# A change to a kernel

A Trainium2 kernel in raw Bass. Each change is traced through the code before it is run; then its result is given, and at the end why.

## The inputs

From the reference program:

~~~python
kernel_name = 'mk_dlrm_tower_d1_rec_r8_782db6'
~~~

The reference program's inputs, by name, type and shape:

~~~text
dense_ctx: float32 [2048, 16]
ids: int32 [2048, 32]
tbl_0: float32 [125000, 64]
tbl_1: float32 [1000, 64]
tbl_2: float32 [1000, 64]
tbl_3: float32 [1250, 64]
tbl_4: float32 [12500, 64]
tbl_5: float32 [1000, 64]
tbl_6: float32 [1250, 64]
tbl_7: float32 [12500, 64]
tbl_8: float32 [1250, 64]
tbl_9: float32 [1000, 64]
tbl_10: float32 [12500, 64]
tbl_11: float32 [1250, 64]
tbl_12: float32 [125000, 64]
tbl_13: float32 [125000, 64]
tbl_14: float32 [12500, 64]
tbl_15: float32 [12500, 64]
tbl_16: float32 [1000, 64]
tbl_17: float32 [12500, 64]
tbl_18: float32 [1000, 64]
tbl_19: float32 [1250, 64]
tbl_20: float32 [1000, 64]
tbl_21: float32 [12500, 64]
tbl_22: float32 [12500, 64]
tbl_23: float32 [1250, 64]
tbl_24: float32 [1000, 64]
tbl_25: float32 [1250, 64]
tbl_26: float32 [1000, 64]
tbl_27: float32 [1000, 64]
tbl_28: float32 [1000, 64]
tbl_29: float32 [1250, 64]
tbl_30: float32 [1000, 64]
tbl_31: float32 [1250, 64]
W_top1: float32 [544, 512]
b_top1: float32 [512]
W_top2: float32 [512, 256]
b_top2: float32 [256]
W_top3: float32 [256, 1]
L0_rec_kernels: float32 [496, 64, 64]
~~~

## The kernel

This version passes the check below.

~~~python
from contextlib import ExitStack
import concourse.bass as bass
from concourse import mybir
B, F, D = 2048, 32, 64
DENSE, H1, H2 = 16, 512, 256
P = 128
NQ = 8
QB = B // NQ
TILES = QB // P
STAGES = F // 2
GATHERS = 2 * TILES
GR = STAGES
XR = 2 * STAGES
IN_FLIGHT = 4
PR = 8
BR = 3
MR = 3
COLS = 4
def pair_index(i, j):
    return i * F - i * (i + 1) // 2 + j - i - 1
TURNED = [(1, 0), (1, 1), (1, 2), (2, 0), (2, 1), (2, 2), (3, 10), (3, 11)]
NT = len(TURNED) * TILES
EVEN = []
_rest = []
for _a in range(STAGES):
    for _m in range(_a):
        if (_a // COLS, _m) not in TURNED:
            _rest.append((_a, _a, _m, _m))
        if len(_rest) == 2:
            EVEN.append(sorted(_rest, key=lambda e: e[2]))
            _rest = []
    if _a % COLS == COLS - 1:
        EVEN.append([(_b - 1, _b, _b - 1, _b) for _b in (_a - 2, _a)])
NE = len(EVEN)
GROUP = 4
NG = NE // GROUP
NS = NE + NT
FIRST = [min(s for s, e in enumerate(EVEN) if any(a in d for d in e)) for a in range(STAGES)]
TURNED_AFTER = [8 + 49 * _i // 20 for _i in range(NT)]
STEPS = []
for _s in range(NE):
    STEPS.append(("even", _s))
    STEPS += [("turned", _i) for _i, _at in enumerate(TURNED_AFTER) if _at == _s]
STEP_OF = {e: s for s, e in enumerate(STEPS)}
K_AT = {}
_n = 0
for _what, _i in STEPS:
    if _what == "even":
        K_AT[_what, _i] = _n
        _n += 2
    elif _i % TILES == 0:
        K_AT[_what, _i // TILES] = _n
        _n += COLS
NK = _n
LAST_TURNED = {c: max(STEP_OF["turned", i] for i in range(NT) if TURNED[i // TILES][0] == c) for c, _ in TURNED}
QUADS_OF_BLOCK = 16
GROUPS_OF_BLOCK = QUADS_OF_BLOCK // GROUP
NB = NG // GROUPS_OF_BLOCK
ZTURNED, ZSHORT = NB, NB + 1
NZ = NB + 2
SUM_ROWS = F
ZLAST = SUM_ROWS + DENSE
K_LOADS = [4, 4, 8] + [16] * 7
K_OF = [n for n, size in enumerate(K_LOADS) for _ in range(size)]
STAGES_AT_ONCE = [1] + [2] * (NQ - 1)
STAGE_AHEAD_OF = [38, 42, 46, NE + 2, NE + 6, NE + 10, NE + 18, NE + 26]
AHEAD, BEHIND = {}, {}
for _a in range(STAGES):
    AHEAD.setdefault((0, max(0, FIRST[_a] - 1)), []).append(("x", 0, _a))
for _q in range(1, NQ):
    for _g, _e in ((1, ("t", 0)), (2, ("h1", 0)), (3, ("h1", 1)), (4, ("h1", 2)), (5, ("h1", 3)),
                   (7, ("h2", 0)), (8, ("h2", 1)), (10, ("y", 0))):
        BEHIND[_q, GROUP * _g + GROUP - 1] = [(_e[0], _q - 1, _e[1])]
    for _a in range(0, STAGES, 2):
        AHEAD.setdefault(divmod(NE * (_q - 1) + STAGE_AHEAD_OF[_a // 2], NE), []).append(("x", _q, _a))
ORDER = [e for q in range(NQ) for s in range(NE) for e in AHEAD.get((q, s), []) + BEHIND.get((q, s), [])] + [("t", NQ - 1, 0)]
PLACE = {e: n for n, e in enumerate(ORDER)}
SUM_BEHIND = (2, 3)
KEEP_Z = {GROUP * (GROUPS_OF_BLOCK * b + 1) - 1: b - 1 for b in range(1, NB)}
KEEP_LAST_Z = GROUP - 1
def dlrm_tower(nc, ids, tables, kmat, dense_t, w1, b1, w2, b2, w3, out):
    fp32, i32 = mybir.dt.float32, mybir.dt.int32
    ALU = mybir.AluOpType
    ACT = mybir.ActivationFunctionType
    AX = mybir.AxisListType
    ctx = ExitStack()
    with ctx:
        def sb(name, shape, dt=fp32):
            return ctx.enter_context(nc.sbuf_tensor(name, shape, dt))
        def pb(name, shape, dt=fp32):
            return ctx.enter_context(nc.psum_tensor(name, shape, dt))
        def sem(name):
            return ctx.enter_context(nc.semaphore(name))
        k_sb = sb("k_sb", [P, NK, P])
        x_t = sb("x_t", [P, XR, QB])
        gathered = sb("gathered", [P, TILES, GR, 2 * D])
        x_half = sb("x_half", [P, 2, D // 2])
        x_fold = sb("x_fold", [P, GR, TILES, 2, D // 4])
        prod = sb("prod", [P, PR, 2, 2 * QB])
        turned = sb("turned", [P, BR, 2, COLS * P])
        z_turned = sb("z_turned", [P, TILES, P])
        z_sb = sb("z_sb", [P, 2, NZ, QB])
        z_nat = sb("z_nat", [P, 2, TILES, SUM_ROWS])
        w1_sb = sb("w1_sb", [P, NZ, H1])
        w2_sb = sb("w2_sb", [P, H1 // P, H2])
        h1_sb = sb("h1_sb", [P, H1 // P, QB])
        h2_sb = sb("h2_sb", [P, H2 // P, QB])
        y_sb = sb("y_sb", [1, QB])
        idx = sb("idx", [P, NQ * STAGES * GATHERS], i32)
        ident = sb("ident", [P, P])
        sel = sb("sel", [P, 62])
        b1_sb = sb("b1_sb", [P, H1 // P])
        b2_sb = sb("b2_sb", [P, H2 // P])
        w3_sb = sb("w3_sb", [P, H2 // P])
        m_ps = pb("m_ps", [P, MR, 2, 512])
        acc = pb("acc", [P, 512])
        tr = pb("tr", [P, 2, 256])
        zeroed = sem("zeroed")
        consts_ready = sem("consts_ready")
        sel_zeroed = sem("sel_zeroed")
        z_zeroed = sem("z_zeroed")
        idx_loaded = sem("idx_loaded")
        k_loaded = [sem(f"k_loaded{n}") for n in range(len(K_LOADS))]
        small_loaded = sem("small_loaded")
        weights_loaded = sem("weights_loaded")
        dense_loaded = [sem(f"dense_loaded{r}") for r in range(2)]
        gather_landed = [sem(f"gather_landed{r}") for r in range(IN_FLIGHT)]
        tr_filled = sem("tr_filled")
        tr_kept = sem("tr_kept")
        step_done = sem("step_done")
        prod_ready = sem("prod_ready")
        reduced = sem("reduced")
        x_halved = sem("x_halved")
        x_folded = sem("x_folded")
        x_summed = sem("x_summed")
        turned_summed = sem("turned_summed")
        z_kept = sem("z_kept")
        h1_summed = sem("h1_summed")
        h1_ready = sem("h1_ready")
        h2_summed = sem("h2_summed")
        h2_ready = sem("h2_ready")
        y_summed = sem("y_summed")
        y_ready = sem("y_ready")
        y_stored = sem("y_stored")
        LAST = NQ - 1
        def place(what, q, n):
            return PLACE[what, q, n] + 1
        def place_of_stage(q, a):
            return place("x", q, a - a % STAGES_AT_ONCE[q])
        def slot(q, a):
            return (q * STAGES + a) % XR
        block = ctx.enter_context(nc.Block())
        @block.gpsimd
        def _(pool):
            nc.gpsimd.memset(ident[:], 0.0).then_inc(zeroed, 1)
            pool.wait_ge(zeroed, 1)
            nc.gpsimd.affine_select(out=ident[:], in_=ident[:], compare_op=ALU.not_equal, fill=1.0,
                                    base=0, pattern=[[-1, P]], channel_multiplier=1).then_inc(consts_ready, 1)
            pool.wait_ge(idx_loaded, 16)
            def halve(k):
                G, n = divmod(k, GATHERS)
                t, f = divmod(n, 2)
                at = gathered[:, t, G % GR, f * D:(f + 1) * D]
                pool.wait_ge(gather_landed[k % IN_FLIGHT], (k // IN_FLIGHT + 1) * 16)
                if k > 1:
                    pool.wait_ge(x_folded, k - 1)
                nc.gpsimd.tensor_tensor(x_half[:, k % 2, :], at[:, 0:D // 2], at[:, D // 2:D], ALU.add).then_inc(x_halved, 1)
            def fold(k):
                G, n = divmod(k, GATHERS)
                t, f = divmod(n, 2)
                pool.wait_ge(x_halved, k + 1)
                if n == 0 and G >= GR:
                    pool.wait_ge(x_summed, G - GR + 1)
                nc.gpsimd.tensor_tensor(x_fold[:, G % GR, t, f, :], x_half[:, k % 2, 0:D // 4],
                                        x_half[:, k % 2, D // 4:D // 2], ALU.add).then_inc(x_folded, 1)
            for k in range(NQ * STAGES * GATHERS):
                G, n = divmod(k, GATHERS)
                q, a = divmod(G, STAGES)
                t, f = divmod(n, 2)
                if k >= IN_FLIGHT:
                    halve(k - IN_FLIGHT)
                if k > IN_FLIGHT:
                    fold(k - IN_FLIGHT - 1)
                if n == 0 and G >= GR:
                    pool.wait_ge(tr_filled, place_of_stage(q - 1, a))
                    pool.wait_ge(x_halved, (G - GR + 1) * GATHERS)
                    if a // COLS in LAST_TURNED:
                        pool.wait_ge(prod_ready, (q - 1) * NS + LAST_TURNED[a // COLS] + 1)
                nc.gpsimd.indirect_dma_start(
                    out=gathered[:, t, G % GR, f * D:(f + 1) * D], out_offset=None, in_=tables[2 * (STAGES - 1 - a) + f],
                    in_offset=bass.IndirectOffsetOnAxis(ap=idx[:, k:k + 1], axis=0),
                ).then_inc(gather_landed[k % IN_FLIGHT], 16)
            for k in range(NQ * STAGES * GATHERS - IN_FLIGHT, NQ * STAGES * GATHERS):
                halve(k)
                fold(k - 1)
            fold(NQ * STAGES * GATHERS - 1)
        @block.sync
        def _(sp):
            sp.dma_start(idx[:], ids).then_inc(idx_loaded, 16)
            at = 0
            for n, size in enumerate(K_LOADS):
                sp.dma_start(k_sb[:, at:at + size, :], kmat[:, at * P:(at + size) * P].rearrange("p (d n) -> p d n", n=P)).then_inc(k_loaded[n], 16)
                at += size
            sp.dma_start(b1_sb[:], b1).then_inc(small_loaded, 16)
            sp.dma_start(b2_sb[:], b2).then_inc(small_loaded, 16)
            sp.dma_start(w3_sb[:], w3).then_inc(small_loaded, 16)
            sp.dma_start(w1_sb[:], w1.rearrange("(k p) n -> p k n", p=P)).then_inc(weights_loaded, 16)
            sp.dma_start(w2_sb[:], w2.rearrange("(k p) n -> p k n", p=P)).then_inc(weights_loaded, 16)
            sp.wait_ge(z_zeroed, 1)
            for q in range(NQ):
                if q >= 2:
                    sp.wait_ge(tr_kept, place("h1", q - 2, H1 // P - 1))
                sp.dma_start(z_sb[SUM_ROWS:ZLAST, q % 2, ZSHORT, :], dense_t[:, q * QB:(q + 1) * QB]).then_inc(dense_loaded[q % 2], 16)
                if q:
                    sp.wait_ge(tr_kept, place("y", q - 1, 0))
                    sp.dma_start(out[:, (q - 1) * QB:q * QB], y_sb[:]).then_inc(y_stored, 16)
            sp.wait_ge(y_ready, 1)
            sp.dma_start(out[:, LAST * QB:NQ * QB], y_sb[:]).then_inc(y_stored, 16)
            sp.wait_ge(y_stored, 16 * NQ)
        @block.scalar
        def _(act):
            def keep_x(q, a):
                act.wait_ge(tr_filled, place("x", q, a))
                n = STAGES_AT_ONCE[q]
                if q >= 2:
                    act.wait_ge(prod_ready, (q - 1) * NS)
                nc.scalar.activation(x_t[:, slot(q, a):slot(q, a) + n, :], tr[:, 0:n, :], ACT.Copy).then_inc(tr_kept, 1)
            def keep_h1(q, n):
                act.wait_ge(tr_filled, place("h1", q, n))
                nc.scalar.activation(h1_sb[:, n, :], tr[:, 0, :], ACT.Relu, bias=b1_sb[:, n:n + 1]).then_inc(tr_kept, 1)
            def keep_h2(q, n):
                act.wait_ge(tr_filled, place("h2", q, n))
                nc.scalar.activation(h2_sb[:, n, :], tr[:, 0, :], ACT.Relu, bias=b2_sb[:, n:n + 1]).then_inc(tr_kept, 1)
            def keep_y(q):
                act.wait_ge(tr_filled, place("y", q, 0))
                if q:
                    act.wait_ge(y_stored, 16 * q)
                nc.scalar.activation(y_sb[:], tr[0:1, 0, :], ACT.Copy).then_inc(tr_kept, 1)
            def keep_sums(q):
                act.wait_ge(tr_filled, place("t", q, 0))
                nc.scalar.activation(z_sb[:, q % 2, ZTURNED, :], tr[:, 0, :], ACT.Copy)
                nc.scalar.activation(z_sb[0:SUM_ROWS, q % 2, ZSHORT, :], tr[0:SUM_ROWS, 1, :], ACT.Copy).then_inc(tr_kept, 1)
            def keep(what, q, n):
                if what == "x":
                    keep_x(q, n)
                elif what == "t":
                    keep_sums(q)
                elif what == "h1":
                    keep_h1(q, n)
                elif what == "h2":
                    keep_h2(q, n)
                else:
                    keep_y(q)
            def keep_z(q, b):
                act.wait_ge(reduced, (q * NE + QUADS_OF_BLOCK * (b + 1)) // 2)
                nc.scalar.activation(z_sb[:, q % 2, b, :], acc[:, 0:QB], ACT.Copy).then_inc(z_kept, 1)
            def sum_turned(q, i, f):
                c, t = divmod(i, TILES)
                act.wait_ge(prod_ready, q * NS + STEP_OF["turned", i] + 1)
                for u in range(2 * COLS):
                    n = 2 * COLS * f + u
                    row = turned[:, (q * NT + i) % BR, f, u * D:(u + 1) * D]
                    last = nc.scalar.activation(row, row, ACT.Copy, accum_out=z_turned[:, t, 16 * c + n:16 * c + n + 1])
                last.then_inc(turned_summed, 1)
            def sums_due(step):
                for f in (1, 0):
                    q, at = divmod(step - SUM_BEHIND[f], NS)
                    if 0 <= q < NQ and STEPS[at][0] == "turned":
                        sum_turned(q, STEPS[at][1], f)
            act.wait_ge(small_loaded, 48)
            for q in range(NQ):
                for s, (kind, n) in enumerate(STEPS):
                    if kind == "even":
                        for what in AHEAD.get((q, n), ()):
                            keep(*what)
                        if n in KEEP_Z:
                            keep_z(q, KEEP_Z[n])
                        if q and n == KEEP_LAST_Z:
                            keep_z(q - 1, NB - 1)
                        for what in BEHIND.get((q, n), ()):
                            keep(*what)
                    sums_due(q * NS + s)
            for step in range(NQ * NS, NQ * NS + max(SUM_BEHIND)):
                sums_due(step)
            keep_z(LAST, NB - 1)
            keep_sums(LAST)
            for n in range(H1 // P):
                act.wait_ge(h1_summed, n + 1)
                nc.scalar.activation(h1_sb[:, n, :], m_ps[:, n // 2, n % 2, 0:QB], ACT.Relu,
                                     bias=b1_sb[:, n:n + 1]).then_inc(h1_ready, 1)
            for n in range(H2 // P):
                act.wait_ge(h2_summed, n + 1)
                nc.scalar.activation(h2_sb[:, n, :], m_ps[:, 2, n, 0:QB], ACT.Relu,
                                     bias=b2_sb[:, n:n + 1]).then_inc(h2_ready, 1)
            act.wait_ge(y_summed, 1)
            act.wait_ge(y_stored, 16 * LAST)
            nc.scalar.activation(y_sb[:], tr[0:1, 0, :], ACT.Copy).then_inc(y_ready, 1)
        @block.vector
        def _(dve):
            nc.vector.memset(sel[:], 0.0).then_inc(sel_zeroed, 1)
            dve.wait_ge(sel_zeroed, 1)
            nc.vector.memset(sel[0:D, 30:31], 1.0).then_inc(consts_ready, 1)
            nc.vector.memset(sel[D:P, 31:32], 1.0).then_inc(consts_ready, 1)
            nc.vector.memset(z_sb[:, :, ZSHORT, :], 0.0).then_inc(z_zeroed, 1)
            def sum_x(q, a):
                G = q * STAGES + a
                dve.wait_ge(x_folded, (G + 1) * GATHERS)
                if q >= 2 and a == 0:
                    dve.wait_ge(tr_filled, place("t", q - 2, 0))
                nc.vector.tensor_reduce(z_nat[:, q % 2, :, 2 * a:2 * a + 2], x_fold[:, G % GR, :, :, :],
                                        axis=AX.X, op=ALU.add).then_inc(x_summed, 1)
            def product(q, e):
                p, r, (one, two) = q * NS + STEP_OF["even", e], q * NE + e, EVEN[e]
                dve.wait_ge(step_done, p + 1)
                if r >= PR:
                    dve.wait_ge(reduced, (r - PR) // 2 + 1)
                m, n = slot(q, one[2]), slot(q, two[2])
                if one[2] != one[3]:
                    other = x_t[:, m:m + 4, :].rearrange("p (e u) n -> p u e n", u=2)
                elif m == n:
                    other = x_t[:, m, :].unsqueeze(1).unsqueeze(1).to_broadcast([P, 2, 2, QB])
                else:
                    other = x_t[:, m:n + 1:n - m, :].unsqueeze(1).to_broadcast([P, 2, 2, QB])
                nc.vector.tensor_tensor(prod[:, r % PR, :, :].rearrange("p u (e n) -> p u e n", e=2),
                                        m_ps[:, p % MR, :, :].rearrange("p u (e n) -> p u e n", e=2),
                                        other, ALU.mult).then_inc(prod_ready, 1)
            def turned_product(q, i):
                c, t = divmod(i, TILES)
                p, r, first = q * NS + STEP_OF["turned", i], q * NT + i, COLS * TURNED[c][0]
                if t == 0:
                    for landed in gather_landed:
                        dve.wait_ge(landed, (q * STAGES + first + COLS) * GATHERS // IN_FLIGHT * 16)
                dve.wait_ge(step_done, p + 1)
                if r >= BR:
                    dve.wait_ge(turned_summed, 2 * (r - BR + 1))
                at = (q * STAGES + first) % GR
                other = gathered[:, t, at:at + COLS, :].rearrange("p c n -> p (c n)").unsqueeze(1).to_broadcast([P, 2, COLS * P])
                nc.vector.tensor_tensor(turned[:, r % BR, :, :], m_ps[:, p % MR, :, :], other, ALU.mult).then_inc(prod_ready, 1)
            for q in range(NQ):
                for kind, n in STEPS:
                    if kind == "turned":
                        turned_product(q, n)
                        continue
                    for what, h, a in AHEAD.get((q, n), ()):
                        if what == "x":
                            for b in range(a, a + STAGES_AT_ONCE[h]):
                                sum_x(h, b)
                    product(q, n)
        @block.tensor
        def _(pe):
            pe.wait_ge(consts_ready, 3)
            def free_tr(what, q, n):
                if PLACE[what, q, n]:
                    pe.wait_ge(tr_kept, PLACE[what, q, n])
            def transpose(q, a):
                G, n = q * STAGES + a, STAGES_AT_ONCE[q]
                for landed in gather_landed:
                    pe.wait_ge(landed, (G + n) * GATHERS // IN_FLIGHT * 16)
                free_tr("x", q, a)
                for c in range(n):
                    for t in range(TILES):
                        last = nc.tensor.transpose(tr[:, c, t * P:(t + 1) * P], gathered[:, t, (G + c) % GR, :], ident[:])
                last.then_inc(tr_filled, 1)
            def sums(q):
                pe.wait_ge(turned_summed, 2 * (q + 1) * NT)
                pe.wait_ge(x_summed, (q + 1) * STAGES)
                for t in range(TILES):
                    nc.tensor.transpose(tr[:, 0, t * P:(t + 1) * P], z_turned[:, t, :], ident[:])
                for t in range(TILES):
                    last = nc.tensor.transpose(tr[0:SUM_ROWS, 1, t * P:(t + 1) * P], z_nat[:, q % 2, t, :], ident[:])
                last.then_inc(tr_filled, 1)
            def layer1(q, n, to, blocks, begin, end):
                for b in blocks:
                    last = nc.tensor.matmul(to, w1_sb[:, b, n * P:(n + 1) * P], z_sb[:, q % 2, b, :],
                                            start=(begin and b == blocks[0]), stop=(end and b == blocks[-1]))
                return last
            def layer2(n, to):
                for c in range(H1 // P):
                    last = nc.tensor.matmul(to, w2_sb[:, c, n * P:(n + 1) * P], h1_sb[:, c, :],
                                            start=(c == 0), stop=(c == H1 // P - 1))
                return last
            def layer3(to):
                for c in range(H2 // P):
                    last = nc.tensor.matmul(to, w3_sb[:, c:c + 1], h2_sb[:, c, :],
                                            start=(c == 0), stop=(c == H2 // P - 1))
                return last
            def fill(what, q, n):
                if what == "x":
                    transpose(q, n)
                    return
                free_tr(what, q, n)
                if what == "t":
                    sums(q)
                elif what == "h1":
                    if n == 0:
                        pe.wait_ge(weights_loaded, 32)
                        pe.wait_ge(z_kept, (q + 1) * NB)
                        pe.wait_ge(dense_loaded[q % 2], 16 * (q // 2 + 1))
                    layer1(q, n, tr[:, 0, :], range(NZ), True, True).then_inc(tr_filled, 1)
                elif what == "h2":
                    pe.wait_ge(tr_kept, place("h1", q, H1 // P - 1))
                    layer2(n, tr[:, 0, :]).then_inc(tr_filled, 1)
                else:
                    pe.wait_ge(tr_kept, place("h2", q, H2 // P - 1))
                    layer3(tr[0:1, 0, :]).then_inc(tr_filled, 1)
            def multiply(q, e):
                p, at = q * NS + STEP_OF["even", e], K_AT["even", e]
                if q == 0:
                    pe.wait_ge(k_loaded[K_OF[at]], 16)
                for a in range(STAGES):
                    if FIRST[a] == e and (a == STAGES - 1 or FIRST[a + 1] != e):
                        pe.wait_ge(tr_kept, place_of_stage(q, a))
                if p >= MR:
                    pe.wait_ge(prod_ready, p - MR + 1)
                for n, (a0, a1, _, _) in enumerate(EVEN[e]):
                    nc.tensor.matmul(m_ps[:, p % MR, 0, n * QB:(n + 1) * QB], k_sb[0:D, at + n, :], x_t[0:D, slot(q, a0), :],
                                     start=True, stop=True)
                    last = nc.tensor.matmul(m_ps[:, p % MR, 1, n * QB:(n + 1) * QB], k_sb[D:P, at + n, :], x_t[D:P, slot(q, a1), :],
                                            start=True, stop=True)
                last.then_inc(step_done, 1)
            def multiply_turned(q, i):
                c, t = divmod(i, TILES)
                p, at, m = q * NS + STEP_OF["turned", i], K_AT["turned", c], TURNED[c][1]
                if q == 0 and t == 0:
                    pe.wait_ge(k_loaded[K_OF[at]], 16)
                    pe.wait_ge(k_loaded[K_OF[at + COLS - 1]], 16)
                if t == 0:
                    pe.wait_ge(tr_kept, place_of_stage(q, m))
                pe.wait_ge(prod_ready, p - MR + 1)
                for f in range(2):
                    last = nc.tensor.matmul(m_ps[:, p % MR, f, :], x_t[f * D:(f + 1) * D, slot(q, m), t * P:(t + 1) * P],
                                            k_sb[f * D:(f + 1) * D, at:at + COLS, :].rearrange("p c n -> p (c n)"),
                                            start=True, stop=True)
                last.then_inc(step_done, 1)
            def reduce(q, g):
                if g % GROUPS_OF_BLOCK == 0 and (q or g):
                    pe.wait_ge(z_kept, q * NB + g // GROUPS_OF_BLOCK)
                for e in range(GROUP * g, GROUP * (g + 1)):
                    row = e % QUADS_OF_BLOCK
                    pe.wait_ge(prod_ready, q * NS + STEP_OF["even", e] + 1)
                    for c in range(4):
                        n, u = divmod(c, 2)
                        last = nc.tensor.matmul(acc[c * 32:c * 32 + 32, 0:QB], sel[:, 30 - 2 * row:62 - 2 * row],
                                                prod[:, (q * NE + e) % PR, u, n * QB:(n + 1) * QB],
                                                start=(row == 0), stop=(row == QUADS_OF_BLOCK - 1))
                    if e % 2:
                        last.then_inc(reduced, 1)
            for q in range(NQ):
                for kind, n in STEPS:
                    if kind == "turned":
                        multiply_turned(q, n)
                        continue
                    for what in AHEAD.get((q, n), ()):
                        fill(*what)
                    multiply(q, n)
                    if n % GROUP == GROUP - 1:
                        if n >= GROUP:
                            reduce(q, n // GROUP - 1)
                        elif q:
                            reduce(q - 1, NG - 1)
                    for what in BEHIND.get((q, n), ()):
                        fill(*what)
            reduce(LAST, NG - 1)
            fill("t", LAST, 0)
            pe.wait_ge(dense_loaded[LAST % 2], 16 * (LAST // 2 + 1))
            pe.wait_ge(z_kept, NQ * NB - 1)
            pe.wait_ge(prod_ready, NQ * NS)
            for n in range(H1 // P):
                layer1(LAST, n, m_ps[:, n // 2, n % 2, 0:QB], range(NB - 1), True, False)
            pe.wait_ge(tr_kept, place("t", LAST, 0))
            pe.wait_ge(z_kept, NQ * NB)
            for n in range(H1 // P):
                layer1(LAST, n, m_ps[:, n // 2, n % 2, 0:QB], (NB - 1, ZTURNED, ZSHORT), False, True).then_inc(h1_summed, 1)
            pe.wait_ge(h1_ready, H1 // P)
            for n in range(H2 // P):
                layer2(n, m_ps[:, 2, n, 0:QB]).then_inc(h2_summed, 1)
            pe.wait_ge(h2_ready, H2 // P)
            pe.wait_ge(tr_kept, len(ORDER))
            layer3(tr[0:1, 0, :]).then_inc(y_summed, 1)
def kernel(**inputs):
    import numpy as np
    import concourse.bacc as bacc
    from concourse.bass_utils import run_bass_kernel_spmd
    ids = np.asarray(inputs["ids"])
    k_in = np.asarray(inputs["L0_rec_kernels"])
    w1_in = np.asarray(inputs["W_top1"])
    ids_l = ids.reshape(NQ, TILES, P, STAGES, 2)[:, :, :, ::-1, :].transpose(2, 0, 3, 1, 4)
    k_l = np.zeros((P, NK, P), k_in.dtype)
    w1_l = np.zeros((NZ, P, H1), w1_in.dtype)
    def pair(i, j):
        p = pair_index(min(i, j), max(i, j))
        return (k_in[p] if i < j else k_in[p].T), w1_in[F + p]
    for e, doubles in enumerate(EVEN):
        b, row = divmod(e, QUADS_OF_BLOCK)
        for n, (a0, a1, u0, u1) in enumerate(doubles):
            for half, (a, u) in enumerate(((a0, u0), (a1, u1))):
                i = 2 * (STAGES - 1 - a) + half
                for t in range(2):
                    j = 2 * (STAGES - 1 - u) + t
                    if i == j or (u0 != u1 and t == half):
                        continue
                    k_l[half * D:half * D + D, K_AT["even", e] + n, t * D:t * D + D], w1_l[b, 32 * (2 * n + half) + 2 * row + t] = pair(i, j)
    for c, (block, m) in enumerate(TURNED):
        for half in range(2):
            i = 2 * (STAGES - 1 - m) + half
            for n in range(2 * COLS):
                a, t = COLS * block + n // 2, n % 2
                j = 2 * (STAGES - 1 - a) + t
                k_l[half * D:half * D + D, K_AT["turned", c] + n // 2, t * D:t * D + D], w1_l[ZTURNED, 16 * c + 8 * half + n] = pair(i, j)
    for f in range(F):
        w1_l[ZSHORT, F - 2 - 2 * (f // 2) + f % 2] = w1_in[f]
    w1_l[ZSHORT, SUM_ROWS:ZLAST] = w1_in[w1_in.shape[0] - DENSE:]
    arrays = {
        "ids": np.ascontiguousarray(ids_l).reshape(P, NQ * STAGES * GATHERS),
        "kmat": k_l.reshape(P, NK * P),
        "dense_t": np.ascontiguousarray(np.asarray(inputs["dense_ctx"]).T),
        "w1": w1_l.reshape(NZ * P, H1),
        "b1": np.ascontiguousarray(np.asarray(inputs["b_top1"]).reshape(H1 // P, P).T),
        "w2": np.ascontiguousarray(inputs["W_top2"]),
        "b2": np.ascontiguousarray(np.asarray(inputs["b_top2"]).reshape(H2 // P, P).T),
        "w3": np.ascontiguousarray(np.asarray(inputs["W_top3"]).reshape(H2 // P, P).T),
    }
    for f in range(F):
        arrays[f"tbl_{f}"] = np.ascontiguousarray(inputs[f"tbl_{f}"])
    nc = bacc.Bacc("TRN2", target_bir_lowering=False, num_devices=1)
    aps = {name: nc.dram_tensor(f"in_{name}", a.shape, mybir.dt.from_np(a.dtype), kind="ExternalInput").ap()
           for name, a in arrays.items()}
    out = nc.dram_tensor("out_y", (1, B), mybir.dt.float32, kind="ExternalOutput").ap()
    dlrm_tower(nc, aps["ids"], [aps[f"tbl_{f}"] for f in range(F)], aps["kmat"], aps["dense_t"],
               aps["w1"], aps["b1"], aps["w2"], aps["b2"], aps["w3"], out)
    r = run_bass_kernel_spmd(nc, [{f"in_{n}": a for n, a in arrays.items()}], core_ids=[0])
    return np.asarray(r.results[0]["out_y"]).reshape(B, 1)
~~~

## The check

Each version is built for the chip and then run in the instruction-level simulator with its race detector on. The run must end, and the outputs must be finite and agree with the reference within bounds. A version can fail by a data race, a semaphore race, a deadlock, NaN or inf, wrong values, a read of memory that it has not written, or a refusal by the build. The simulator fills memory that was never written with NaN and refuses most reads of bytes that still belong to an earlier tile.

## Change 1, to the kernel above

~~~diff
--- before.py
+++ after.py
@@ -13,13 +13,18 @@
 XR = 2 * STAGES
 IN_FLIGHT = 4
 PR = 8
-BR = 3
+BA = 4
+BD = 1
 MR = 3
 COLS = 4
 def pair_index(i, j):
     return i * F - i * (i + 1) // 2 + j - i - 1
-TURNED = [(1, 0), (1, 1), (1, 2), (2, 0), (2, 1), (2, 2), (3, 10), (3, 11)]
+TURNED = [(1, _m) for _m in range(4)] + [(2, _m) for _m in range(4)] + [(3, _m) for _m in range(8)]
 NT = len(TURNED) * TILES
+BY_VECTOR = [_i % 8 in (0, 3, 5) for _i in range(NT)]
+RANK = [sum(v == BY_VECTOR[_i] for v in BY_VECTOR[:_i]) for _i in range(NT)]
+NTD = sum(BY_VECTOR)
+NTA = NT - NTD
 EVEN = []
 _rest = []
 for _a in range(STAGES):
@@ -32,19 +37,23 @@
     if _a % COLS == COLS - 1:
         EVEN.append([(_b - 1, _b, _b - 1, _b) for _b in (_a - 2, _a)])
 NE = len(EVEN)
-GROUP = 4
+GROUP = 2
 NG = NE // GROUP
 NS = NE + NT
 FIRST = [min(s for s, e in enumerate(EVEN) if any(a in d for d in e)) for a in range(STAGES)]
-TURNED_AFTER = [8 + 49 * _i // 20 for _i in range(NT)]
-STEPS = []
-for _s in range(NE):
-    STEPS.append(("even", _s))
-    STEPS += [("turned", _i) for _i, _at in enumerate(TURNED_AFTER) if _at == _s]
-STEP_OF = {e: s for s, e in enumerate(STEPS)}
+TURNED_FIRST = [min(NE - 1, _i + 4) for _i in range(NT)]
+TURNED_LATER = list(range(NT))
+def order_of(turned_after):
+    steps = []
+    for e in range(NE):
+        steps.append(("even", e))
+        steps += [("turned", i) for i, at in enumerate(turned_after) if at == e]
+    return steps
+STEPS = [order_of(TURNED_FIRST)] + [order_of(TURNED_LATER)] * (NQ - 1)
+STEP_OF = [{e: s for s, e in enumerate(steps)} for steps in STEPS]
 K_AT = {}
 _n = 0
-for _what, _i in STEPS:
+for _what, _i in STEPS[0]:
     if _what == "even":
         K_AT[_what, _i] = _n
         _n += 2
@@ -52,28 +61,32 @@
         K_AT[_what, _i // TILES] = _n
         _n += COLS
 NK = _n
-LAST_TURNED = {c: max(STEP_OF["turned", i] for i in range(NT) if TURNED[i // TILES][0] == c) for c, _ in TURNED}
+LAST_TURNED = [{c: max(at["turned", i] for i in range(NT) if TURNED[i // TILES][0] == c) for c, _ in TURNED} for at in STEP_OF]
 QUADS_OF_BLOCK = 16
 GROUPS_OF_BLOCK = QUADS_OF_BLOCK // GROUP
 NB = NG // GROUPS_OF_BLOCK
-ZTURNED, ZSHORT = NB, NB + 1
-NZ = NB + 2
+TURNED_OF_BLOCK = P // (4 * COLS)
+ZB = len(TURNED) // TURNED_OF_BLOCK
+ZTURNED, ZSHORT = NB, NB + ZB
+NZ = NB + ZB + 1
 SUM_ROWS = F
 ZLAST = SUM_ROWS + DENSE
 K_LOADS = [4, 4, 8] + [16] * 7
 K_OF = [n for n, size in enumerate(K_LOADS) for _ in range(size)]
 STAGES_AT_ONCE = [1] + [2] * (NQ - 1)
-STAGE_AHEAD_OF = [38, 42, 46, NE + 2, NE + 6, NE + 10, NE + 18, NE + 26]
+STAGE_AHEAD_OF = [NE - 2, NE - 1, NE + 2, NE + 3, NE + 7, NE + 11, NE + 19, NE + 23]
 AHEAD, BEHIND = {}, {}
 for _a in range(STAGES):
     AHEAD.setdefault((0, max(0, FIRST[_a] - 1)), []).append(("x", 0, _a))
 for _q in range(1, NQ):
-    for _g, _e in ((1, ("t", 0)), (2, ("h1", 0)), (3, ("h1", 1)), (4, ("h1", 2)), (5, ("h1", 3)),
-                   (7, ("h2", 0)), (8, ("h2", 1)), (10, ("y", 0))):
-        BEHIND[_q, GROUP * _g + GROUP - 1] = [(_e[0], _q - 1, _e[1])]
+    AHEAD[_q, 1] = [("xsum", _q - 1, 0)]
+    AHEAD[_q, 5] = [("t", _q - 1, 0)]
+    for _n, _e in enumerate((("h1", 0), ("h1", 1), ("h1", 2), ("h1", 3), ("h2", 0), ("h2", 1), ("y", 0))):
+        BEHIND[_q, 2 * GROUP * (_n + 1) + GROUP - 1] = [(_e[0], _q - 1, _e[1])]
     for _a in range(0, STAGES, 2):
         AHEAD.setdefault(divmod(NE * (_q - 1) + STAGE_AHEAD_OF[_a // 2], NE), []).append(("x", _q, _a))
-ORDER = [e for q in range(NQ) for s in range(NE) for e in AHEAD.get((q, s), []) + BEHIND.get((q, s), [])] + [("t", NQ - 1, 0)]
+ORDER = [e for q in range(NQ) for s in range(NE) for e in AHEAD.get((q, s), []) + BEHIND.get((q, s), [])]
+ORDER += [("xsum", NQ - 1, 0), ("t", NQ - 1, 0)]
 PLACE = {e: n for n, e in enumerate(ORDER)}
 SUM_BEHIND = (2, 3)
 KEEP_Z = {GROUP * (GROUPS_OF_BLOCK * b + 1) - 1: b - 1 for b in range(1, NB)}
@@ -97,8 +110,9 @@
         x_half = sb("x_half", [P, 2, D // 2])
         x_fold = sb("x_fold", [P, GR, TILES, 2, D // 4])
         prod = sb("prod", [P, PR, 2, 2 * QB])
-        turned = sb("turned", [P, BR, 2, COLS * P])
-        z_turned = sb("z_turned", [P, TILES, P])
+        turned_act = sb("turned_act", [P, BA, 2, COLS * P])
+        turned_dve = sb("turned_dve", [P, BD, 2, COLS * P])
+        z_turned = sb("z_turned", [P, 2, TILES, ZB * P])
         z_sb = sb("z_sb", [P, 2, NZ, QB])
         z_nat = sb("z_nat", [P, 2, TILES, SUM_ROWS])
         w1_sb = sb("w1_sb", [P, NZ, H1])
@@ -133,7 +147,8 @@
         x_halved = sem("x_halved")
         x_folded = sem("x_folded")
         x_summed = sem("x_summed")
-        turned_summed = sem("turned_summed")
+        summed_act = sem("summed_act")
+        summed_dve = sem("summed_dve")
         z_kept = sem("z_kept")
         h1_summed = sem("h1_summed")
         h1_ready = sem("h1_ready")
@@ -184,8 +199,8 @@
                 if n == 0 and G >= GR:
                     pool.wait_ge(tr_filled, place_of_stage(q - 1, a))
                     pool.wait_ge(x_halved, (G - GR + 1) * GATHERS)
-                    if a // COLS in LAST_TURNED:
-                        pool.wait_ge(prod_ready, (q - 1) * NS + LAST_TURNED[a // COLS] + 1)
+                    if a // COLS in LAST_TURNED[q - 1]:
+                        pool.wait_ge(prod_ready, (q - 1) * NS + LAST_TURNED[q - 1][a // COLS] + 1)
                 nc.gpsimd.indirect_dma_start(
                     out=gathered[:, t, G % GR, f * D:(f + 1) * D], out_offset=None, in_=tables[2 * (STAGES - 1 - a) + f],
                     in_offset=bass.IndirectOffsetOnAxis(ap=idx[:, k:k + 1], axis=0),
@@ -197,13 +212,15 @@
         @block.sync
         def _(sp):
             sp.dma_start(idx[:], ids).then_inc(idx_loaded, 16)
-            at = 0
-            for n, size in enumerate(K_LOADS):
-                sp.dma_start(k_sb[:, at:at + size, :], kmat[:, at * P:(at + size) * P].rearrange("p (d n) -> p d n", n=P)).then_inc(k_loaded[n], 16)
-                at += size
             sp.dma_start(b1_sb[:], b1).then_inc(small_loaded, 16)
             sp.dma_start(b2_sb[:], b2).then_inc(small_loaded, 16)
             sp.dma_start(w3_sb[:], w3).then_inc(small_loaded, 16)
+            at = 0
+            for n, size in enumerate(K_LOADS):
+                if n > 2:
+                    sp.wait_ge(x_halved, 5 * (n - 2))
+                sp.dma_start(k_sb[:, at:at + size, :], kmat[:, at * P:(at + size) * P].rearrange("p (d n) -> p d n", n=P)).then_inc(k_loaded[n], 16)
+                at += size
             sp.dma_start(w1_sb[:], w1.rearrange("(k p) n -> p k n", p=P)).then_inc(weights_loaded, 16)
             sp.dma_start(w2_sb[:], w2.rearrange("(k p) n -> p k n", p=P)).then_inc(weights_loaded, 16)
             sp.wait_ge(z_zeroed, 1)
@@ -236,15 +253,19 @@
                 if q:
                     act.wait_ge(y_stored, 16 * q)
                 nc.scalar.activation(y_sb[:], tr[0:1, 0, :], ACT.Copy).then_inc(tr_kept, 1)
-            def keep_sums(q):
+            def keep_sums_of_x(q):
+                act.wait_ge(tr_filled, place("xsum", q, 0))
+                nc.scalar.activation(z_sb[0:SUM_ROWS, q % 2, ZSHORT, :], tr[0:SUM_ROWS, 0, :], ACT.Copy).then_inc(tr_kept, 1)
+            def keep_turned(q):
                 act.wait_ge(tr_filled, place("t", q, 0))
-                nc.scalar.activation(z_sb[:, q % 2, ZTURNED, :], tr[:, 0, :], ACT.Copy)
-                nc.scalar.activation(z_sb[0:SUM_ROWS, q % 2, ZSHORT, :], tr[0:SUM_ROWS, 1, :], ACT.Copy).then_inc(tr_kept, 1)
+                nc.scalar.activation(z_sb[:, q % 2, ZTURNED:ZTURNED + ZB, :], tr[:, 0:ZB, :], ACT.Copy).then_inc(tr_kept, 1)
             def keep(what, q, n):
                 if what == "x":
                     keep_x(q, n)
+                elif what == "xsum":
+                    keep_sums_of_x(q)
                 elif what == "t":
-                    keep_sums(q)
+                    keep_turned(q)
                 elif what == "h1":
                     keep_h1(q, n)
                 elif what == "h2":
@@ -256,20 +277,21 @@
                 nc.scalar.activation(z_sb[:, q % 2, b, :], acc[:, 0:QB], ACT.Copy).then_inc(z_kept, 1)
             def sum_turned(q, i, f):
                 c, t = divmod(i, TILES)
-                act.wait_ge(prod_ready, q * NS + STEP_OF["turned", i] + 1)
+                act.wait_ge(prod_ready, q * NS + STEP_OF[q]["turned", i] + 1)
                 for u in range(2 * COLS):
                     n = 2 * COLS * f + u
-                    row = turned[:, (q * NT + i) % BR, f, u * D:(u + 1) * D]
-                    last = nc.scalar.activation(row, row, ACT.Copy, accum_out=z_turned[:, t, 16 * c + n:16 * c + n + 1])
-                last.then_inc(turned_summed, 1)
+                    row = turned_act[:, (q * NTA + RANK[i]) % BA, f, u * D:(u + 1) * D]
+                    last = nc.scalar.activation(row, row, ACT.Copy,
+                                                accum_out=z_turned[:, q % 2, t, 16 * c + n:16 * c + n + 1])
+                last.then_inc(summed_act, 1)
             def sums_due(step):
                 for f in (1, 0):
                     q, at = divmod(step - SUM_BEHIND[f], NS)
-                    if 0 <= q < NQ and STEPS[at][0] == "turned":
-                        sum_turned(q, STEPS[at][1], f)
+                    if 0 <= q < NQ and STEPS[q][at][0] == "turned" and not BY_VECTOR[STEPS[q][at][1]]:
+                        sum_turned(q, STEPS[q][at][1], f)
             act.wait_ge(small_loaded, 48)
             for q in range(NQ):
-                for s, (kind, n) in enumerate(STEPS):
+                for s, (kind, n) in enumerate(STEPS[q]):
                     if kind == "even":
                         for what in AHEAD.get((q, n), ()):
                             keep(*what)
@@ -283,7 +305,8 @@
             for step in range(NQ * NS, NQ * NS + max(SUM_BEHIND)):
                 sums_due(step)
             keep_z(LAST, NB - 1)
-            keep_sums(LAST)
+            keep_sums_of_x(LAST)
+            keep_turned(LAST)
             for n in range(H1 // P):
                 act.wait_ge(h1_summed, n + 1)
                 nc.scalar.activation(h1_sb[:, n, :], m_ps[:, n // 2, n % 2, 0:QB], ACT.Relu,
@@ -302,15 +325,16 @@
             nc.vector.memset(sel[0:D, 30:31], 1.0).then_inc(consts_ready, 1)
             nc.vector.memset(sel[D:P, 31:32], 1.0).then_inc(consts_ready, 1)
             nc.vector.memset(z_sb[:, :, ZSHORT, :], 0.0).then_inc(z_zeroed, 1)
-            def sum_x(q, a):
+            def sum_x(q, a, n):
                 G = q * STAGES + a
-                dve.wait_ge(x_folded, (G + 1) * GATHERS)
+                dve.wait_ge(x_folded, (G + n) * GATHERS)
                 if q >= 2 and a == 0:
-                    dve.wait_ge(tr_filled, place("t", q - 2, 0))
-                nc.vector.tensor_reduce(z_nat[:, q % 2, :, 2 * a:2 * a + 2], x_fold[:, G % GR, :, :, :],
-                                        axis=AX.X, op=ALU.add).then_inc(x_summed, 1)
+                    dve.wait_ge(tr_filled, place("xsum", q - 2, 0))
+                at = G % GR
+                nc.vector.tensor_reduce(z_nat[:, q % 2, :, 2 * a:2 * a + 2 * n].rearrange("p t (s f) -> p s t f", f=2),
+                                        x_fold[:, at:at + n, :, :, :], axis=AX.X, op=ALU.add).then_inc(x_summed, n)
             def product(q, e):
-                p, r, (one, two) = q * NS + STEP_OF["even", e], q * NE + e, EVEN[e]
+                p, r, (one, two) = q * NS + STEP_OF[q]["even", e], q * NE + e, EVEN[e]
                 dve.wait_ge(step_done, p + 1)
                 if r >= PR:
                     dve.wait_ge(reduced, (r - PR) // 2 + 1)
@@ -326,26 +350,49 @@
                                         other, ALU.mult).then_inc(prod_ready, 1)
             def turned_product(q, i):
                 c, t = divmod(i, TILES)
-                p, r, first = q * NS + STEP_OF["turned", i], q * NT + i, COLS * TURNED[c][0]
+                p, first = q * NS + STEP_OF[q]["turned", i], COLS * TURNED[c][0]
                 if t == 0:
-                    for landed in gather_landed:
-                        dve.wait_ge(landed, (q * STAGES + first + COLS) * GATHERS // IN_FLIGHT * 16)
+                    dve.wait_ge(x_halved, (q * STAGES + first + COLS) * GATHERS)
                 dve.wait_ge(step_done, p + 1)
-                if r >= BR:
-                    dve.wait_ge(turned_summed, 2 * (r - BR + 1))
+                if BY_VECTOR[i]:
+                    r = q * NTD + RANK[i]
+                    to = turned_dve[:, r % BD, :, :]
+                    if r >= BD:
+                        dve.wait_ge(summed_dve, r - BD + 1)
+                else:
+                    r = q * NTA + RANK[i]
+                    to = turned_act[:, r % BA, :, :]
+                    if r >= BA:
+                        dve.wait_ge(summed_act, 2 * (r - BA + 1))
                 at = (q * STAGES + first) % GR
                 other = gathered[:, t, at:at + COLS, :].rearrange("p c n -> p (c n)").unsqueeze(1).to_broadcast([P, 2, COLS * P])
-                nc.vector.tensor_tensor(turned[:, r % BR, :, :], m_ps[:, p % MR, :, :], other, ALU.mult).then_inc(prod_ready, 1)
+                nc.vector.tensor_tensor(to, m_ps[:, p % MR, :, :], other, ALU.mult).then_inc(prod_ready, 1)
+            def sum_turned(q, i):
+                c, t = divmod(i, TILES)
+                dve.wait_ge(prod_ready, q * NS + STEP_OF[q]["turned", i] + 1)
+                if q >= 2:
+                    dve.wait_ge(tr_filled, place("t", q - 2, 0))
+                nc.vector.tensor_reduce(z_turned[:, q % 2, t, 16 * c:16 * c + 16],
+                                        turned_dve[:, (q * NTD + RANK[i]) % BD, :, :].rearrange("p f (u n) -> p f u n", n=D),
+                                        axis=AX.X, op=ALU.add).then_inc(summed_dve, 1)
+            waiting = []
             for q in range(NQ):
-                for kind, n in STEPS:
+                for s, (kind, n) in enumerate(STEPS[q]):
                     if kind == "turned":
+                        if BY_VECTOR[n] and len(waiting) == BD:
+                            sum_turned(*waiting.pop(0))
                         turned_product(q, n)
+                        if BY_VECTOR[n]:
+                            waiting.append((q, n))
                         continue
                     for what, h, a in AHEAD.get((q, n), ()):
                         if what == "x":
-                            for b in range(a, a + STAGES_AT_ONCE[h]):
-                                sum_x(h, b)
+                            sum_x(h, a, STAGES_AT_ONCE[h])
                     product(q, n)
+                    if waiting and n % GROUP == GROUP - 1:
+                        sum_turned(*waiting.pop(0))
+            for one in waiting:
+                sum_turned(*one)
         @block.tensor
         def _(pe):
             pe.wait_ge(consts_ready, 3)
@@ -354,20 +401,23 @@
                     pe.wait_ge(tr_kept, PLACE[what, q, n])
             def transpose(q, a):
                 G, n = q * STAGES + a, STAGES_AT_ONCE[q]
-                for landed in gather_landed:
-                    pe.wait_ge(landed, (G + n) * GATHERS // IN_FLIGHT * 16)
+                pe.wait_ge(x_halved, (G + n) * GATHERS)
                 free_tr("x", q, a)
                 for c in range(n):
                     for t in range(TILES):
                         last = nc.tensor.transpose(tr[:, c, t * P:(t + 1) * P], gathered[:, t, (G + c) % GR, :], ident[:])
                 last.then_inc(tr_filled, 1)
-            def sums(q):
-                pe.wait_ge(turned_summed, 2 * (q + 1) * NT)
+            def sums_of_x(q):
                 pe.wait_ge(x_summed, (q + 1) * STAGES)
                 for t in range(TILES):
-                    nc.tensor.transpose(tr[:, 0, t * P:(t + 1) * P], z_turned[:, t, :], ident[:])
-                for t in range(TILES):
-                    last = nc.tensor.transpose(tr[0:SUM_ROWS, 1, t * P:(t + 1) * P], z_nat[:, q % 2, t, :], ident[:])
+                    last = nc.tensor.transpose(tr[0:SUM_ROWS, 0, t * P:(t + 1) * P], z_nat[:, q % 2, t, :], ident[:])
+                last.then_inc(tr_filled, 1)
+            def sums_of_turned(q):
+                pe.wait_ge(summed_act, 2 * (q + 1) * NTA)
+                pe.wait_ge(summed_dve, (q + 1) * NTD)
+                for b in range(ZB):
+                    for t in range(TILES):
+                        last = nc.tensor.transpose(tr[:, b, t * P:(t + 1) * P], z_turned[:, q % 2, t, b * P:(b + 1) * P], ident[:])
                 last.then_inc(tr_filled, 1)
             def layer1(q, n, to, blocks, begin, end):
                 for b in blocks:
@@ -389,8 +439,10 @@
                     transpose(q, n)
                     return
                 free_tr(what, q, n)
-                if what == "t":
-                    sums(q)
+                if what == "xsum":
+                    sums_of_x(q)
+                elif what == "t":
+                    sums_of_turned(q)
                 elif what == "h1":
                     if n == 0:
                         pe.wait_ge(weights_loaded, 32)
@@ -404,7 +456,7 @@
                     pe.wait_ge(tr_kept, place("h2", q, H2 // P - 1))
                     layer3(tr[0:1, 0, :]).then_inc(tr_filled, 1)
             def multiply(q, e):
-                p, at = q * NS + STEP_OF["even", e], K_AT["even", e]
+                p, at = q * NS + STEP_OF[q]["even", e], K_AT["even", e]
                 if q == 0:
                     pe.wait_ge(k_loaded[K_OF[at]], 16)
                 for a in range(STAGES):
@@ -420,7 +472,7 @@
                 last.then_inc(step_done, 1)
             def multiply_turned(q, i):
                 c, t = divmod(i, TILES)
-                p, at, m = q * NS + STEP_OF["turned", i], K_AT["turned", c], TURNED[c][1]
+                p, at, m = q * NS + STEP_OF[q]["turned", i], K_AT["turned", c], TURNED[c][1]
                 if q == 0 and t == 0:
                     pe.wait_ge(k_loaded[K_OF[at]], 16)
                     pe.wait_ge(k_loaded[K_OF[at + COLS - 1]], 16)
@@ -437,7 +489,7 @@
                     pe.wait_ge(z_kept, q * NB + g // GROUPS_OF_BLOCK)
                 for e in range(GROUP * g, GROUP * (g + 1)):
                     row = e % QUADS_OF_BLOCK
-                    pe.wait_ge(prod_ready, q * NS + STEP_OF["even", e] + 1)
+                    pe.wait_ge(prod_ready, q * NS + STEP_OF[q]["even", e] + 1)
                     for c in range(4):
                         n, u = divmod(c, 2)
                         last = nc.tensor.matmul(acc[c * 32:c * 32 + 32, 0:QB], sel[:, 30 - 2 * row:62 - 2 * row],
@@ -446,7 +498,7 @@
                     if e % 2:
                         last.then_inc(reduced, 1)
             for q in range(NQ):
-                for kind, n in STEPS:
+                for kind, n in STEPS[q]:
                     if kind == "turned":
                         multiply_turned(q, n)
                         continue
@@ -461,16 +513,17 @@
                     for what in BEHIND.get((q, n), ()):
                         fill(*what)
             reduce(LAST, NG - 1)
-            fill("t", LAST, 0)
+            fill("xsum", LAST, 0)
             pe.wait_ge(dense_loaded[LAST % 2], 16 * (LAST // 2 + 1))
             pe.wait_ge(z_kept, NQ * NB - 1)
             pe.wait_ge(prod_ready, NQ * NS)
             for n in range(H1 // P):
                 layer1(LAST, n, m_ps[:, n // 2, n % 2, 0:QB], range(NB - 1), True, False)
+            fill("t", LAST, 0)
             pe.wait_ge(tr_kept, place("t", LAST, 0))
             pe.wait_ge(z_kept, NQ * NB)
             for n in range(H1 // P):
-                layer1(LAST, n, m_ps[:, n // 2, n % 2, 0:QB], (NB - 1, ZTURNED, ZSHORT), False, True).then_inc(h1_summed, 1)
+                layer1(LAST, n, m_ps[:, n // 2, n % 2, 0:QB], range(NB - 1, NZ), False, True).then_inc(h1_summed, 1)
             pe.wait_ge(h1_ready, H1 // P)
             for n in range(H2 // P):
                 layer2(n, m_ps[:, 2, n, 0:QB]).then_inc(h2_summed, 1)
@@ -506,7 +559,7 @@
             for n in range(2 * COLS):
                 a, t = COLS * block + n // 2, n % 2
                 j = 2 * (STAGES - 1 - a) + t
-                k_l[half * D:half * D + D, K_AT["turned", c] + n // 2, t * D:t * D + D], w1_l[ZTURNED, 16 * c + 8 * half + n] = pair(i, j)
+                k_l[half * D:half * D + D, K_AT["turned", c] + n // 2, t * D:t * D + D], w1_l[ZTURNED + c // TURNED_OF_BLOCK, 16 * (c % TURNED_OF_BLOCK) + 8 * half + n] = pair(i, j)
     for f in range(F):
         w1_l[ZSHORT, F - 2 - 2 * (f // 2) + f % 2] = w1_in[f]
     w1_l[ZSHORT, SUM_ROWS:ZLAST] = w1_in[w1_in.shape[0] - DENSE:]
~~~

### Trace

1. The diff in order.
- Constants: `BR` becomes `BA`=4 and `BD`=1. `TURNED` has 16 entries, so NT=32. `BY_VECTOR`/`RANK` give NTD=12, NTA=20. `GROUP`=2. `STEPS`, `STEP_OF`, `LAST_TURNED` become per-q lists.
- `ZB`, `ZTURNED`, `ZSHORT`, `NZ`, `STAGE_AHEAD_OF`, `AHEAD`, `BEHIND`, `ORDER` change; "t" splits into "xsum" and "t".
- Buffers: `turned_act`, `turned_dve`, a doubled and wider `z_turned`. Semaphores: `summed_act`, `summed_dve`.
- Pool: `LAST_TURNED[q - 1]`. Sync: small loads first, k loads paced on `x_halved`.
- Scalar: split keeps, sums only for non-vector steps.
- Vector: paired `sum_x`, its own `sum_turned`, waits on `x_halved`.
- Tensor: transposes wait on `x_halved`; split sums; tail reordered. Host: `w1_l` index.

2. Counts. Of 120 pairs (a, m), turned takes 16+16+32=64, leaving 56, or 28 quads. Each block of four adds one diagonal entry, so NE=32, NG=16, GROUPS_OF_BLOCK=8, NB=2. The rest per block is 6, 6, 22, 22, all even, so no pair is dropped. NS=64. NK=32·2+16·4=128, and `K_LOADS` sums to 128. ZB=2, ZTURNED=2, ZSHORT=4, NZ=5. These agree.

3. Space in bytes per partition: k_sb 65536, x_t 32768, gathered 16384, x_half 256, x_fold 4096, prod 32768, turned_act 16384, turned_dve 4096, z_turned 4096, z_sb 10240, z_nat 512, w1 10240, w2 4096, h1 4096, h2 2048, y 1024, idx 2048, ident 512, sel 248, small 32. The sum is 211480. The Trainium skill's SBUF page gives about 208 KiB usable, 212992. About 1.5 KB remains. It fits, narrowly.

4. Is a schedule key overwritten by `AHEAD[_q, 1] = ...` or `AHEAD[_q, 5] = ...`? Stage keys fall at even 30, 31 of q-1 and 2, 3, 7, 11, 19, 23 of q. No collision. `BEHIND` keys are 5, 9, 13, 17, 21, 25, 29. At 5, "t" in AHEAD precedes h1. Every `ORDER` entry has one fill and one keep in the same sequence, the tail's two included.

5. Does waiting on `x_halved` cause a cycle? Halving trails gathers by four, so stage G is fully halved only after the four gathers of G+1 are issued.
- Turned block 1 of q (after even 0) needs gather (q,8), which needs block 2 of q-1: last i=15, after even 15 (19 when q-1=0).
- Block 2 (after even 8) needs gather (q,12), which needs turned 31 of q-1, finished before q starts.
- Block 3 (after even 16) needs gather (q+1,0): it waits for `tr_filled` of (q,0), done, and block 0 is absent from `LAST_TURNED`.
- The transpose of stages 14, 15 at even 23 needs the same gather. `sum_x` there needs fold through stage 15, issued in (q+1,1), which waits only for an early transpose.
- Fold of (q+1,0) waits `x_summed` of (q,0), reduced at even 30 of q-1.
- Stages 2, 3 of q at even 31 of q-1 need gathers through (q,4)/(q,5), allowed after even 7 or 11 of q-1.
No cycle.

6. Does `x_halved` order the data? `halve(k)` follows `pool.wait_ge(gather_landed[k % IN_FLIGHT], ...)`, and only then increments. A count of (G+n)·4 therefore covers every landing. The overwriting gather still waits for the transposes, the halves and the last turned product.

7. Sync pacing: n=9 waits for 35 halves; q=0 issues 64 gathers with no dependence on k. Even entries start at even `at`, so both halves sit in one load; turned waits both ends.

8. `turned_act`: slot (20q+rank)%4. A product of rank r waits `summed_act >= 2*(r-3)`. ACT increments run f=0 at step+2, f=1 at step+3, with f=1 first inside one step, so that count means ranks through r-4 are complete. Four ranks span at least four steps, even for the bunch after even 31 in q=0, so ACT needs no later product. `turned_dve`: rank r waits `summed_dve >= r`; the pop before `turned_product` supplies it. In q=0, product 29 pops 27, and 29 is summed after even 1 of q=1, before "t" at even 5. In later q, 29 is summed after even 31. Nothing is left out.

9. `z_turned`: c=15 reaches column 256 = ZB·P, and every (c, t) is written by one engine. Rewriting half q%2 is ordered on Vector by `tr_filled` of "t" q-2; ACT itself has passed `keep_turned(q-2)` at (q-1, 5). PE waits both sums; ACT's last sum of q is at step 2 of q+1, well before even 5.

10. Vector operands. `sum_x` reads [P,n,2,2,16] and writes [P,n,2,2] with matching order; four free dims match the skill's 4-D layout, and `at` is even so at+2 stays within 16. The increment is n=2: values jump past odd ones, harmless to `>=`. The skill's overview says compute semaphores step by 1, though, and the printed lines do not show whether the builder minds. `sum_turned` reduces [P,2,8,64] into [P,16]: 16 elements either way, in order 8f+u, matching ACT and the host rows; a strict shape check would object, but none is shown.

11. PSUM and reduction. `tr` is one 2 KiB bank; "t" uses both rows, "xsum" row 0 on 32 partitions, each freed through `tr_kept`. `reduce` group 7 runs at even 17, where `keep_z(q,0)` waits 16q+8; group 8 at 19 waits `z_kept` 2q+1. The last group of q-1 runs at even 1, as does `KEEP_LAST_Z`; group 0 at 3 waits 2q. Product r=8 needs `reduced` 1, given at even 3.

12. z_sb and z_nat. `sum_x(q,0)` waits "xsum" q-2. ZSHORT's ACT copy comes after the memset through `x_summed`. Slot q%2 was last read by h1 of q-2, whose outputs ACT already kept.

13. Tail: PE does reduce, xsum, partial layer1 (block 0) into four banks, then t, then blocks 1..4 with no start. ACT does the trailing sums, keep_z, xsum, t: same order, no cycle. `prod_ready >= NQ*NS` frees m_ps.

14. Host: row 16·(c%8)+8·half+n in block 2+c//8 matches the transposed `z_turned`. No old name remains in use.

15. No fault follows. The riskiest access is the gather ring read under `x_halved`, closed by `halve`'s own `gather_landed` wait and the per-q `prod_ready` wait. What is left is builder strictness over the [P,16] reduce output, the increment of 2 and the tight space. The forecast is a pass.

Verdict before the run: it passes the check (chance of passing: 80 in 100).

### Result

The version passed the check. It also gave the right result on a Trainium2 chip.

## Why change 1 passed

A near version deadlocked:

~~~text
DeadlockException: Deadlock detected!
simulate(): machine quiescent with 18 timeline(s) still parked — deadlock:
  Core 0: ACT waits for PE, PE waits for ACT.
  Core 0: ACT is stuck at I-5035 (Activation, kernel.py:248): tr_filled (Sem123) is 19 and must be >= 20. PE I-11138 (Matmult, kernel.py:415) would add 1, but comes 10 instructions after I-11125, where PE is stuck; 117 more instructions would add to it.
  Core 0: PE is stuck at I-11125 (EventSemaphore, just before kernel.py:475): tr_kept (Sem124) is 19 and must be >= 20. ACT I-5035 (Activation, kernel.py:248) would add 1, but ACT is stuck at it; 117 more instructions would add to it.
  Core 0: DVE is stuck at I-8218 (Ev
~~~

From that version to this one (the hunks that bear on the fault; 9 others are left out):

~~~diff
--- before.py
+++ after.py
@@ -75,19 +75,17 @@
 K_OF = [n for n, size in enumerate(K_LOADS) for _ in range(size)]
 STAGES_AT_ONCE = [1] + [2] * (NQ - 1)
-STAGE_AHEAD_OF = [26, 30, NE + 1, NE + 5, NE + 9, NE + 13, NE + 17, NE + 21]
+STAGE_AHEAD_OF = [NE - 2, NE - 1, NE + 2, NE + 3, NE + 7, NE + 11, NE + 19, NE + 23]
 AHEAD, BEHIND = {}, {}
 for _a in range(STAGES):
     AHEAD.setdefault((0, max(0, FIRST[_a] - 1)), []).append(("x", 0, _a))
 for _q in range(1, NQ):
-    AHEAD[_q, 7] = [("xsum", _q - 1, 0)]
-    AHEAD[_q, 11] = [("t", _q - 1, 0)]
-    for _g, _e in ((2, ("h1", 0)), (3, ("h1", 1)), (4, ("h1", 2)), (5, ("h1", 3)), (6, ("h2", 0)), (7, ("h2", 1))):
-        BEHIND[_q, GROUP * _g + GROUP - 1] = [(_e[0], _q - 1, _e[1])]
-    if _q > 1:
-        BEHIND[_q, GROUP - 1] = [("y", _q - 2, 0)]
+    AHEAD[_q, 1] = [("xsum", _q - 1, 0)]
+    AHEAD[_q, 5] = [("t", _q - 1, 0)]
+    for _n, _e in enumerate((("h1", 0), ("h1", 1), ("h1", 2), ("h1", 3), ("h2", 0), ("h2", 1), ("y", 0))):
+        BEHIND[_q, 2 * GROUP * (_n + 1) + GROUP - 1] = [(_e[0], _q - 1, _e[1])]
     for _a in range(0, STAGES, 2):
         AHEAD.setdefault(divmod(NE * (_q - 1) + STAGE_AHEAD_OF[_a // 2], NE), []).append(("x", _q, _a))
 ORDER = [e for q in range(NQ) for s in range(NE) for e in AHEAD.get((q, s), []) + BEHIND.get((q, s), [])]
-ORDER += [("y", NQ - 2, 0), ("xsum", NQ - 1, 0), ("t", NQ - 1, 0)]
+ORDER += [("xsum", NQ - 1, 0), ("t", NQ - 1, 0)]
 PLACE = {e: n for n, e in enumerate(ORDER)}
 SUM_BEHIND = (2, 3)
~~~

The rule comes from the code. `multiply` waits `pe.wait_ge(tr_kept, place_of_stage(q, a))` at step `FIRST[a]`. PE itself fills that stage at its `AHEAD` step, just before `multiply` there, so for q of 1 and up the fill must come no later than the first use.

`EVEN[4]` is (5,4),(6,4) and `EVEN[5]` holds (6,5),(7,4). So `FIRST[6]` is 4 and `FIRST[7]` is 5, and `multiply(1, 4)` needs pair (6, 7).

The near version had `NE + 5` as fourth entry of `STAGE_AHEAD_OF`. Sixteen fills belong to q=0; the pairs of q=1 follow with counts 17, 18, 19 and 20, so `("x", 1, 6)` is the 20th. PE waited for 20 keeps at even 4, while its fill stood at even 5. This matches the message: both counters at 19, ACT waiting for 20, and the missing add on PE 10 instructions further on. The near `ORDER` has 137 entries, and 20 + 117 = 137. That the parked wait is the one in `multiply(1, 4)` follows from these counts; the message names no step.

The new list puts that pair at `NE + 3`. The others also come in time: 4 at 2, 8 at 7, 10 at 11, 12 at 19, 14 at 23, against `FIRST` 4, 8, 12, 20, 24.

The trace in hindsight. No step decided it. Step 4 pairs fills with keeps and tests key collisions, and step 5 follows the gather ring; neither sets `FIRST` against `STAGE_AHEAD_OF`, the check the near version fails. Step 5's "No cycle" therefore left out PE's own `tr_kept` wait in `multiply`, though its words hold for this version.

Two details of step 5 are false. One is "which waits only for an early transpose". That gather also has `pool.wait_ge(x_halved, (G - GR + 1) * GATHERS)`, satisfied long before. The other is that a stage is halved "only after the four gathers of G+1 are issued". `halve(k - IN_FLIGHT)` stands before the gather of `k`, so three of them suffice; the slot waits sit at `n == 0`, so the argument is unchanged.

Step 8 is also wrong that 29 of q=0 "is summed after even 1 of q=1". Turned 0 of q=1 follows even 0 and has `BY_VECTOR[0]` true, so it pops 29 before its own product; that is still before "t" at even 5.

The space total recounts to 211480 bytes. Step 10 rested on unseen builder behaviour; the run settles that the increment by 2 and the [P,16] reduce output are accepted, and the build that the space fits.

To carry over. When a fill schedule is retuned by a hand-written list on an in-order engine, compare each fill's step with the first step on that same engine that waits for its result.
